# A change to a kernel

A Trainium2 kernel in raw Bass for eight cores. Each change is traced through the code before it is run; then its result is given, and at the end why.

## The inputs

The reference program's inputs, by name, type and shape, before any split over the cores:

~~~text
x: float32 [16, 256, 128]
ctx_1024: float32 [16, 64, 128]
mask_BxS2_bf0: bool [16, 64]
mask_BxS2_bk0: bool [16, 64]
g_xattn: float32 [2]
g_ffn: float32 [2]
L0_xattn_Wq: float32 [128, 128]
L0_xattn_bq: float32 [128]
L0_xattn_Wk: float32 [128, 128]
L0_xattn_bk: float32 [128]
L0_xattn_Wv: float32 [128, 128]
L0_xattn_bv: float32 [128]
L0_xattn_Wo: float32 [128, 128]
L0_xattn_bo: float32 [128]
L0_ffn_router_w: float32 [128, 4]
L0_ffn_router_b: float32 [4]
L0_ffn_w1: float32 [4, 128, 512]
L0_ffn_w3: float32 [4, 128, 512]
L0_ffn_w2: float32 [4, 512, 128]
L1_xattn_ln_x_w: float32 [128]
L1_xattn_ln_x_b: float32 [128]
L1_xattn_ln_l_w: float32 [128]
L1_xattn_ln_l_b: float32 [128]
L1_xattn_Wq: float32 [128, 512]
L1_xattn_Wkv: float32 [128, 1024]
L1_xattn_q_scale: float32 [64]
L1_xattn_k_scale: float32 [64]
L1_xattn_Wo: float32 [512, 128]
L1_xattn_ln_o_w: float32 [128]
L1_xattn_ln_o_b: float32 [128]
L1_ffn_Wg: float32 [8, 128]
L1_ffn_routing_bias: float32 [8]
L1_ffn_W1: float32 [8, 341, 128]
L1_ffn_W2: float32 [8, 341, 128]
L1_ffn_W3: float32 [8, 128, 341]
L1_ffn_Ws1: float32 [341, 128]
L1_ffn_Ws2: float32 [341, 128]
L1_ffn_Ws3: float32 [128, 341]
~~~

## The kernel

This version passes the check below. Parts that the changes do not touch are left out, as marked.

~~~python
from contextlib import ExitStack
import concourse.bass as bass
import numpy as np
from concourse import mybir
F32 = mybir.dt.float32
F32R = mybir.dt.float32r
I32 = mybir.dt.int32
U8 = mybir.dt.uint8
ACT = mybir.ActivationFunctionType
ALU = mybir.AluOpType
AX = mybir.AxisListType
P = 128
NCORES = 8
NB, NT, NCTX = 16 // NCORES, 256, 64
TOK, CTX = NB * NT, NB * NCTX
TILES = TOK // P
# ... lines 17 to 19 left out
KEYS = NT + NCTX
F0, F1 = 512, 341
E0, K0, E1, K1 = 4, 2, 8, 4
QPOS = NT - NCTX
NEG = -float(np.finfo(np.float32).max)
BARRED = -2.0 ** 100
LN_EPS = 1e-5
MAGIC = 0x5F3759DF
COLS = ["bq", "bq_swap", "bk", "bk_swap", "bv", "ln_l_w", "ln_l_b", "ln_x_w", "ln_x_b", "q_scale", "k_scale"]
ROWS = {"router_b": E0, "routing_bias": E1, "ln_o_w": P, "ln_o_b": P, "g": 4}
ROW_AT, _n = {}, 0
for _k, _w in ROWS.items():
    ROW_AT[_k] = (_n, _n + _w)
    _n += _w
NROWS = _n
class Layer:
# ... lines 36 to 43 left out
        self.units = -(-self.hidden // P)
# ... lines 45 to 61 left out
    def cols(self):
        return 2 * self.hidden + self.units * P
    def at(self, u):
# ... lines 65 to 73 left out
L0 = Layer("f0", E0, F0, E0, K0, 2)
L1 = Layer("f1", E1 + 1, F1, E1, K1, 3)
SEL_AT = {L0.name: 0, L1.name: len(L0.patterns) * P}
SEL_COLS = (len(L0.patterns) + len(L1.patterns)) * P
SEL_ROWS = P
WA_COLS = 3 * INNER
# ... lines 80 to 84 left out
W0_PIECES, WA_PIECES, W1_PIECES = by_units(L0, W0_UNITS), pieces(WA_COLS, WA_COLS // 2), by_units(L1, W1_UNITS)
W0_EARLY, W0_NEXT, W1_IN_L0 = 10, 2, 5
def constants():
    inv = (1.0 / np.float32(10000.0) ** (np.arange(0, C0, 2, dtype=np.float32) / C0)).astype(np.float32)
    t = np.arange(NT, dtype=np.float32)[:, None] * inv[None, :]
    cos = np.repeat(np.cos(t), 2, axis=1)
    sin = np.repeat(np.sin(t), 2, axis=1)
    sin[:, ::2] *= -1.0
    cos, sin = (np.tile(a, (1, H0)).T.astype(np.float32) for a in (cos, sin))
    scale = np.float32(C0 ** -0.5)
    rope = np.concatenate([cos[:, :NCTX], sin[:, :NCTX], cos[:, QPOS:] * scale, sin[:, QPOS:] * scale], 1)
    eye = np.eye(P, dtype=np.float32)
    p = np.arange(P)
    head_of = (p[:, None] // C0 % 4 == np.arange(4)[None, :]).astype(np.float32)
    vsel = (p[:, None] // 64 + 2 * (np.arange(64)[None, :] // 32) == np.arange(64)[None, :] % 32 // C0).astype(np.float32)
    barred = (np.arange(NCTX)[None, :] > p[:, None] % 64).astype(np.float32)
    tri0, tri1 = (np.tile(np.tril(np.ones((n, n), np.float32), -1).reshape(1, n * n), (P, 1)) for n in (E0, E1))
    sel = np.zeros((SEL_ROWS, SEL_COLS), np.float32)
    for L in (L0, L1):
# ... lines 104 to 114 stand in the diff
    wq, wk = a["L0_xattn_Wq"], a["L0_xattn_Wk"]
    both = lambda v: np.tile(v, P // C1)
    colv = {"bq": a["L0_xattn_bq"], "bq_swap": a["L0_xattn_bq"][swap], "bk": a["L0_xattn_bk"],
            "bk_swap": a["L0_xattn_bk"][swap], "bv": a["L0_xattn_bv"], "ln_l_w": a["L1_xattn_ln_l_w"],
            "ln_l_b": a["L1_xattn_ln_l_b"], "ln_x_w": a["L1_xattn_ln_x_w"], "ln_x_b": a["L1_xattn_ln_x_b"],
            "q_scale": both(a["L1_xattn_q_scale"]), "k_scale": both(a["L1_xattn_k_scale"])}
    rowv = {"router_b": a["L0_ffn_router_b"],
            "routing_bias": a["L1_ffn_routing_bias"], "ln_o_w": a["L1_xattn_ln_o_w"], "ln_o_b": a["L1_xattn_ln_o_b"],
            "g": np.concatenate([a["g_xattn"], a["g_ffn"]])}
    pad, keep = a["mask_BxS2_bf0"], a["mask_BxS2_bk0"]
    cat9 = lambda shared, w: np.concatenate([shared[None], w])
    def ffn(L, up, gate, down):
        e, h = (np.array(v) for v in zip(*L.order))
        rows = np.zeros((L.units * P, P), np.float32)
        rows[:L.hidden] = down[e, h]
        ups, gates = up[e, :, h].T, gate[e, :, h].T
# ... lines 131 to 148 stand in the diff
        "w1": ffn(L1, n1(1), n1(2), n1(3)),
    }
def build(nc, ins, out):
    ctx = ExitStack()
    ds = bass.ds
    with ctx:
        def sb(name, shape, dt=F32, scope=ctx):
            return scope.enter_context(nc.sbuf_tensor(name, shape, dt))
        def sem(name):
# ... lines 158 to 172 stand in the diff
        rs, nmr = sb("rs", [P, 3, TILES]), sb("nmr", [P, TILES])
        xn = sb("xn", [P, TILES, P])
        ctx_hi, ctx_lo = (sb(n, [P, CTX], F32R) for n in ("ctx_hi", "ctx_lo"))
        warm = sb("warm", [P, 1])
        g2 = sb("g2", [P, TILES, P], F32R)
# ... lines 178 to 195 left out
        w0_raw, w0_lo, w0_hi = split_weights("w0", L0.cols, scope_b)
        scope_b.close()
        scope_a = ExitStack()
        ctxr = sb("ctxr", [P, P], scope=scope_a)
        ctx_stat, ctx_mv = sb("ctx_stat", [P, 6], scope=scope_a), sb("ctx_mv", [P, 2], scope=scope_a)
# ... lines 201 to 210 stand in the diff
        sred = sb("sred", [P, H0], scope=scope_a)
        pT = sb("pT", [P, 8, P], scope=scope_a)
        per_sum = sb("per_sum", [P, NB, NCTX], scope=scope_a)
        om_rows = sb("om_rows", [P, NB, P], scope=scope_a)
        oT = sb("oT", [P, NB, P], scope=scope_a)
# ... lines 216 to 232 left out
        c_stat, c_mv = sb("c_stat", [P, 2, 6], scope=scope_c), sb("c_mv", [P, 2, 2], scope=scope_c)
        qks = sb("qks", [P, 1], scope=scope_c)
        lno = sb("lno", [P, 2, P], scope=scope_c)
# ... lines 236 to 268 stand in the diff
        c_setup, c_xn, c_t, c_lat32, c_hi, c_lo, c_proj, c_qk, c_sq, c_ss, c_v, c_rq, c_kcn, c_kn, c_turned, c_tq, c_tk = (
            sem(n) for n in (
                "c_setup", "c_rows", "c_rows_turned", "c_lat32", "c_kv_hi", "c_kv_lo", "c_projected", "c_qk_read",
                "c_squares", "c_sums", "c_values_read", "c_norms", "c_ctx_keys_normed", "c_keys_normed", "c_qk_turned", "c_qT", "c_kT"))
        c_s, c_sm, c_nb, c_exp, c_rd, c_pn, c_pt, c_p0, c_p1, c_p2, c_pv, c_o, c_y, c_yd, c_x = (sem(n) for n in (
            "c_scores", "c_masked", "c_bias", "c_exp", "c_sum_reciprocals", "c_p_normed", "c_p_turned", "c_pT0",
            "c_pT1", "c_pT2", "c_pv", "c_oT", "c_y", "c_y_read", "c_x"))
        class FfnSems:
            def __init__(self, L):
                self.rows, self.turned, self.x_hi, self.x_lo, self.logits, self.shifted, self.gate_exp, self.gates, \
                    self.gates_turned, self.gT, self.up, self.silu, self.h, self.gated, self.hi, self.lo, self.down, \
                    self.spread, self.y_read, self.y_turned, self.x = (sem(f"{L.name}_{n}") for n in (
# ... lines 281 to 293 left out
        WORK = START + RAMP + [w for both in BESIDE_SLOT.values() for part in both for w in part] + END
# ... lines 295 to 313 left out
        def beside(m):
            return BESIDE_SLOT.get(m, ([], []))
        block = ctx.enter_context(nc.Block())
        @block.sync
        def _(sp):
# ... lines 319 to 332 stand in the diff
                sp.dma_start(w1_raw[:, at:at + width], ins["w1"][:, at:at + width]).then_inc(w1_loaded[n], 16)
            rows_out = out.rearrange("(t p) d -> p t d", p=P)
            for b in range(NB):
# ... lines 336 to 342 stand in the diff
                return pool.tensor_tensor(lo[:, at:at + width], raw[:, at:at + width],
                                          hi[:, at:at + width].bitcast(F32), ALU.subtract)
            def w1_lo_part(u):
                pool.wait_ge(w1_hi_made, u + 1)
                lo_part(w1_raw, w1_hi, w1_lo, L1.at(u), L1.unit_cols(u)).then_inc(w1_lo_made, 1)
            def h_low(L, u):
                S, w = S_OF[L.name], L.width[u]
                if u >= HS_BUFS:
                    pool.wait_ge(S.down, u - HS_BUFS + 1)
                pool.wait_ge(S.hi, u + 1)
                pool.tensor_tensor(h_lo[0:w, u % HS_BUFS, :], h32[0:w, u % H_BUFS, :],
                                   h_hi[0:w, u % HS_BUFS, :].bitcast(F32), ALU.subtract).then_inc(S.lo, 1)
            def p_normed(m, t):
                pool.wait_ge(c_rd, 2 * m + t + 1)
                for it in (2 * t, 2 * t + 1):
                    p = sc[:, m % 3, it, :]
                    ins_ = pool.tensor_tensor(p, p, smalls[m % 3][:, 3, it:it + 1].to_broadcast([P, KEYS]), ALU.mult)
                ins_.then_inc(c_pn, 1)
            def w0_lo_part(u):
                pool.wait_ge(w0_hi_made, u + 1)
                lo_part(w0_raw, w0_hi, w0_lo, L0.at(u), L0.unit_cols(u)).then_inc(w0_lo_made, 1)
# ... lines 364 to 379 stand in the diff
                    pool.tensor_tensor(ctx_lo[:, :], ctx32[:, :], ctx_hi[:, :].bitcast(F32), ALU.subtract)\
                        .then_inc(c_clo, 1)
                w0_lo_part(u)
            pool.wait_ge(S_OF[L0.name].rows, 1)
# ... lines 384 to 396 stand in the diff
            pool.wait_ge(c_rq, 1)
            keys = kc32[:, :].rearrange("p (h c) -> p h c", h=H1)
            pool.tensor_tensor(keys, keys, rqb[:, 1, 0:H1].unsqueeze(2).to_broadcast([P, H1, C1]), ALU.mult)\
# ... lines 400 to 403 left out
                for u in rest[m * len(rest) // SLOTS:(m + 1) * len(rest) // SLOTS]:
                    w1_lo_part(u)
            for u in range(L1.units):
# ... lines 407 to 446 stand in the diff
                        mm = pe.matmul(bank[1 + g][64 * b:64 * b + 64, 0:256], qT[32 * g:32 * g + 32, b, :],
# ... lines 448 to 463 stand in the diff
                    for h in (2 * g, 2 * g + 1):
                        mm = pe.transpose(bank[5 + h // 4][:, (h % 4) * P:(h % 4 + 1) * P],
# ... lines 466 to 471 stand in the diff
                    pe.wait_ge(done, 1)
                    for h in range(4 * k, 4 * k + 4):
                        i, o = divmod(h, 2)
                        mm = pe.matmul(bank[7][32 * i:32 * i + 32, 256:384], C("vsel")[:, 32 * o:32 * o + 32], pT[:, h, :],
                                       start=(o == 0), stop=(o == 1))
                    mm.then_inc(a_sum, 1)
                    for i in (2 * k, 2 * k + 1):
                        for b in range(NB):
                            for o in range(2):
# ... lines 481 to 493 stand in the diff
                for to, w0 in ((bank[1], INNER), (bank[2], 2 * INNER)):
                    for q, (xt, wt) in enumerate(((ctx_hi, wa_hi), (ctx_hi, wa_lo), (ctx_lo, wa_hi))):
                        mm = pe.matmul(to[:, :], xt[:, :], wt[:, w0:w0 + INNER], start=(q == 0), stop=(q == 2))
                    mm.then_inc(c_kvc, 1)
            def ffn(L, w_hi, w_lo, split_done):
# ... lines 499 to 526 left out
                def down(u):
                    w, at = L.width[u], L.at(u) + 2 * L.width[u]
# ... lines 529 to 535 left out
                if L is L0:
                    pe.wait_ge(a_rows, 1)
                pe.wait_ge(S.rows, 1)
# ... lines 539 to 542 left out
                for u in range(L.units):
                    up(u)
                    if u == GATES_IN:
                        pe.wait_ge(S.gates, 1)
                        for t in range(TILES):
                            mm = pe.transpose(bank[X_BANK][:, t * P:(t + 1) * P], g2[:, t, :].bitcast(F32), eye[:, :])
                        mm.then_inc(S.gates_turned, 1)
                    for v in range(L.units):
                        if L.down_slot(v) == u:
# ... lines 552 to 557 stand in the diff
                        at = SEL_AT[L.name] + p * P
                        pe.matmul(bank[G_BANKS[p % 2]][:, :], sel[:, at:at + P], gT[:, :], start=True,
                                  stop=True).then_inc(S.spread, 1)
                for v in range(L.units):
# ... lines 562 to 567 left out
            def c_work(w):
                n, to = WORK.index(w), bank_of(w)
# ... lines 570 to 594 left out
                else:
                    if w[0] == "tq":
                        pe.wait_ge(c_qk, QK_TILES.index(("p", "q", 2 * b + 1)) + 1)
# ... lines 598 to 605 left out
            def c_scores(m, t):
                b, g = divmod(m, 4)
                pe.wait_ge(c_tq, TQ.index(("tq", b, g // 2 * 2)) + 1)
                pe.wait_ge(c_tk, TK.index(("tk", b, g // 2 * 2)) + 1)
# ... lines 610 to 615 left out
            def c_turn_p(m, kt):
# ... lines 617 to 621 left out
                at = kt * P if kt < 2 or b == 0 else KEYS - P
                r = P if kt < 2 or b == 1 else NCTX
                for it in range(4):
                    t, half = divmod(it, 2)
                    to = half * NT + t * P
                    mm = pe.transpose(bank[PT_BANKS[kt]][0:r, to:to + P], sc[:, m % 3, it, at:at + r], eye[:, :])
                mm.then_inc(c_pt, 1)
            def c_values(m):
# ... lines 630 to 632 left out
                pe.wait_ge(c_v, V_TILES.index(("p", "v", 2 * b + 1)) + 1)
# ... lines 634 to 644 left out
            def pass_c():
# ... lines 646 to 658 left out
                for m in range(SLOTS):
                    first, second = beside(m)
# ... lines 661 to 668 left out
                    if m + AHEAD < SLOTS:
                        c_scores(m + AHEAD, 1)
                    c_values(m)
# ... lines 672 to 684 stand in the diff
            keep_clock_up(4)
            ffn(L1, w1_hi, w1_lo, lambda u: pe.wait_ge(w1_lo_made, u + 1))
        @block.scalar
        def _(act):
            def hi_part(raw, hi, at, width):
                return act.copy(hi[:, at:at + width], raw[:, at:at + width])
            def w0_hi_part(u):
                act.wait_ge(w0_loaded[u // W0_UNITS], 16)
                hi_part(w0_raw, w0_hi, L0.at(u), L0.unit_cols(u)).then_inc(w0_hi_made, 1)
            def w1_hi_part(u):
                act.wait_ge(w1_loaded[u // W1_UNITS], 16)
                hi_part(w1_raw, w1_hi, L1.at(u), L1.unit_cols(u)).then_inc(w1_hi_made, 1)
# ... lines 697 to 719 stand in the diff
                act.wait_ge(a_mean, 2)
                act.copy(om_rows[:, :, :], omT[:, :].unsqueeze(2).to_broadcast([P, NB, P])).then_inc(a_om, 1)
                act.wait_ge(c_c32, 1)
                act.copy(ctx_hi[:, :], ctx32[:, :]).then_inc(c_chi, 1)
                for g in range(4):
# ... lines 725 to 734 stand in the diff
                    ins_ = act.activation(xn[:, t, :], x[:, t, :], ACT.Identity, scale=rs[:, 1, t:t + 1],
                                          bias=nmr[:, t:t + 1])
                ins_.then_inc(a_rows, 1)
            def c_context_in():
# ... lines 739 to 742 left out
                act.copy(vc32[:, :], bank[2][:, :]).then_inc(c_vc, 1)
            def ffn(L):
# ... lines 745 to 751 left out
                def h_high(u):
# ... lines 753 to 758 left out
                    act.copy(h_hi[0:w, u % HS_BUFS, :], h32[0:w, u % H_BUFS, :]).then_inc(S.hi, 1)
                act.wait_ge(S.turned, 1)
                act.copy(xs_hi[:, :], bank[X_BANK][:, :]).then_inc(S.x_hi, 1)
# ... lines 762 to 766 left out
                act.activation(gex[:, :, 0:E], lgd[:, :, 0:E], ACT.Exp).then_inc(S.gate_exp, 1)
                for u in range(L.units):
                    silu(u)
                    if u == GATES_IN:
                        act.wait_ge(S.gates_turned, 1)
                        act.copy(gT[:, :], bank[X_BANK][:, :]).then_inc(S.gT, 1)
# ... lines 773 to 784 left out
                act.wait_ge(S.down, L.units)
                act.copy(acc[:, :], bank[Y_BANK][:, :]).then_inc(S.y_read, 1)
            def c_inputs():
                act.wait_ge(c_t, 1)
                for to, done in ((kv_hi, c_hi), (lat32, c_lat32)):
                    act.activation(to[:, :], bank[7][:, :], ACT.Identity, scale=col("ln_l_w"),
                                   bias=col("ln_l_b")).then_inc(done, 1)
            def c_work(w):
                from_ = bank_of(w)
                if w[0] == "p":
                    _, kind, t = w
                    act.wait_ge(c_proj, PROJECTED.index(w) + 1)
                    if kind == "v":
                        act.copy(v32[:, t, :], from_[:, :]).then_inc(c_v, 1)
                        return
                    n = QK_TILES.index(w)
                    act.copy((q32 if kind == "q" else k32)[:, t, :], from_[:, :]).then_inc(c_qk, 1)
# ... lines 802 to 808 left out
                act.wait_ge(c_turned, TURNS.index(w) + 1)
                if w[0] == "tq":
                    act.copy(qcT[:, b, c:c + 2, :].rearrange("p a b -> p (a b)"), from_[:, :]).then_inc(c_tq, 1)
                elif w[0] == "tc":
                    for k in range(NB):
                        ins_ = act.activation(kcT[:, k, :, NT:KEYS],
                                              from_[:, :].rearrange("p (c j) -> p c j", c=4)[:, :, k * NCTX:(k + 1) * NCTX],
                                              ACT.Copy, scale=qks[:, 0:1])
                    ins_.then_inc(c_tk, 1)
                else:
                    act.activation(kcT[:, b, c:c + 2, 0:NT], from_[:, :].rearrange("p (c j) -> p c j", c=2), ACT.Copy,
                                   scale=qks[:, 0:1]).then_inc(c_tk, 1)
            def c_exps(m, t):
# ... lines 822 to 824 left out
                for it in (2 * t, 2 * t + 1):
                    s_ = sc[:, m % 3, it, :]
                    at = (1 + 4 * b + t) * H1 + 2 * g + it % 2
                    ins_ = act.activation(s_, s_, ACT.Exp, scale=rqb[:, 1, at:at + 1], bias=small[:, 1, it:it + 1],
                                          accum_out=small[:, 2, it:it + 1])
                ins_.then_inc(c_exp, 1)
            def c_p_in(m):
# ... lines 832 to 835 left out
                act.copy(pcT[:, m % 2, 0, :], bank[PT_BANKS[0]][:, :]).then_inc(c_p0, 1)
                if m >= MIDDLE_BY_ACT:
                    act.wait_ge(c_pt, 3 * m + 2)
                    act.copy(pcT[:, m % 2, 1, :], bank[PT_BANKS[1]][:, :]).then_inc(c_p1, 1)
                act.wait_ge(c_pt, 3 * m + 3)
                part = slice(NCTX * b, NCTX * (b + 1))
                act.copy(pcT[part, m % 2, 2, :], bank[PT_BANKS[2]][part, :]).then_inc(c_p2, 1)
            def c_o_in(m):
                b, g = divmod(m, 4)
                act.wait_ge(c_pv, m + 1)
                act.copy(ocT[:, b, g, :], bank[4][:, 0:NT]).then_inc(c_o, 1)
            def pass_c():
# ... lines 848 to 857 left out
                for m in range(SLOTS):
                    first, second = beside(m)
# ... lines 860 to 874 left out
        def _(dve):
            done = [0]
            def link(ins_):
                done[0] += 1
                ins_.then_inc(own, 1)
                dve.wait_ge(own, done[0])
# ... lines 881 to 898 left out
            def row_stats(tiles):
                for t in tiles:
                    ins_ = dve.bn_stats(stat[:, t, :], tile(t))
                link(ins_)
                for t in tiles:
                    ins_ = dve.bn_aggr(mv[:, t, :], stat[:, t, :])
                link(ins_)
            def rows_in(tiles, mul=1.0, add=LN_EPS):
                some = range(TILES)[tiles]
                r = rsqrt(mv[:, tiles, 1], len(some), mul, add)
                for i, t in enumerate(some):
                    ins_ = dve.tensor_scalar(xn[:, t, :], tile(t), mv[:, t, 0:1], r[:, i:i + 1], ALU.subtract, ALU.mult)
                return ins_
            def a_add(product, t):
                xs = x[:, :, :].rearrange("p (b t) d -> p t b d", t=2)[:, t]
# ... lines 914 to 920 stand in the diff
                dve.wait_ge(ctx_loaded, 16)
                link(dve.bn_stats(stat[:, 2, :], ctxr[:, :]))
                for t in (1, 2, 3):
                    ins_ = dve.bn_aggr(mv[:, t, :], stat[:, t, :])
                link(ins_)
                r = rsqrt(mv[:, 1:4, 1], 3, at=1, buf=rs)
                for b in range(NB):
# ... lines 928 to 934 stand in the diff
                dve.scalar_tensor_tensor(out=kr, in0=b3(bank[6][:, 0:CTX]), scalar=col("bk"), in1=wide(C("cos_k"), NB),
                                         op0=ALU.add, op1=ALU.mult)
                link(dve.scalar_tensor_tensor(out=b3(ktmp[:, :]), in0=b3(bank[6][:, CTX:2 * CTX]), scalar=col("bk_swap"),
                                              in1=wide(C("sin_k"), NB), op0=ALU.add, op1=ALU.mult))
# ... lines 939 to 946 stand in the diff
                link(dve.scalar_tensor_tensor(out=qr2[:, :, :], in0=b3(bank[0][:, 384:512]), scalar=col("bq_swap"),
                                              in1=wide(C("sin_q"), NB), op0=ALU.add, op1=ALU.mult))
                dve.tensor_tensor(qT[:, :, :], qr1[:, :, :], qr2[:, :, :], ALU.add).then_inc(a_q, 1)
                dve.tensor_scalar(ctxr[:, :], ctxr[:, :], mv[:, 2, 0:1], r[:, 1:2], ALU.subtract, ALU.mult)\
                   .then_inc(c_cn, 1)
# ... lines 952 to 958 stand in the diff
                                  C("vsel").rearrange("p (o c) -> p o c", o=2).unsqueeze(1).to_broadcast([P, NB * 4, 2, 32]),
                                  ALU.mult).then_inc(a_vbd, 1)
                for g in range(4):
                    part = slice(4 * g, 4 * g + 4)
                    scores = bank[1 + g][:, 0:256].rearrange("p (h j) -> p h j", h=4)
                    dve.wait_ge(a_s, g + 1)
                    link(dve.tensor_reduce(sred[:, part], scores, AX.X, ALU.max))
# ... lines 966 to 974 stand in the diff
                dve.wait_ge(a_sum, 2)
                link(dve.reciprocal(per_sum[:, :, :].rearrange("p b j -> p (b j)"), bank[7][:, 256:384]))
                dve.wait_ge(a_pv, 1)
                dve.tensor_tensor(oT[:, :, P - NCTX:P], b3(bank[1][:, 0:P]), per_sum[:, :, :], ALU.mult).then_inc(a_oT, 1)
                dve.wait_ge(a_y, 1)
# ... lines 980 to 982 left out
                dve.scalar_tensor_tensor(out=nmr[:, :], in0=mv[:, :, 0], scalar=-1.0, in1=r, op0=ALU.mult, op1=ALU.mult)\
                   .then_inc(a_nmr, 1)
                for t in (1, 3):
                    ins_ = dve.tensor_scalar(xn[:, t, :], tile(t), mv[:, t, 0:1], r[:, t:t + 1], ALU.subtract, ALU.mult)
                ins_.then_inc(S_OF[L0.name].rows, 1)
            def ffn(L):
                S, E, G, sh = S_OF[L.name], L.E, L.gates, L.shared
                hot = ghot[:, :, sh:sh + E]
                def route():
# ... lines 992 to 994 left out
                    bias, tri = ("router_b", "tri0") if L is L0 else ("routing_bias", "tri1")
# ... lines 996 to 1021 left out
                def hidden(u):
# ... lines 1023 to 1028 left out
                    if L.pattern[u] is None:
                        ins_ = dve.scalar_tensor_tensor(out=h, in0=a, scalar=tg[0:w, L.g:L.g + 1], in1=b,
                                                        op0=ALU.mult, op1=ALU.mult)
                    else:
                        ins_ = dve.tensor_tensor(h, a, b, ALU.mult)
                    ins_.then_inc(S.h, 1)
                def gate(u):
# ... lines 1036 to 1041 left out
                    dve.tensor_tensor(h, h, bank[G_BANKS[p % 2]][0:w, :], ALU.mult).then_inc(S.gated, 1)
                if L is L1:
                    rows_in(slice(2, TILES)).then_inc(S.rows, 1)
# ... lines 1045 to 1054 left out
                for b in range(NB):
                    xs = x[:, 2 * b:2 * b + 2, :]
                    y = bank[X_BANK][:, b * NT:(b + 1) * NT].rearrange("p (t d) -> p t d", t=2)
                    dve.tensor_tensor(xs, y, xs, ALU.add).then_inc(S.x, 1)
# ... lines 1059 to 1078 left out
            def c_norms(b):
# ... lines 1080 to 1083 left out
                dve.wait_ge(c_qk, QK_TILES.index(("p", "k", 2 * b + 1)) + 1)
                for t in (2 * b, 2 * b + 1):
                    ins_ = scaled(k32[:, t, :], sum_at("k", t))
                ins_.then_inc(c_kn, 1)
            def c_masked(m, t):
# ... lines 1089 to 1092 left out
                for half in range(2):
                    it = 2 * t + half
                    dve.wait_ge(c_s, 4 * m + it + 1)
                    dve.tensor_tensor_reduce(sc[:, m % 3, it, :], bank[half][:, 0:KEYS], key_row[:, b, :], 1.0, NEG,
                                             ALU.add, ALU.max, small[:, 0, it:it + 1]).then_inc(c_sm, 1)
# ... lines 1098 to 1195 left out
    ins = {k: nc.dram_tensor(f"in_{k}", a.shape, mybir.dt.from_np(a.dtype), kind="ExternalInput").ap()
           for k, a in arrays[0].items()}
# ... lines 1198 to 1201 left out
~~~

## The check

Each version is built for the chip and then run in the instruction-level simulator with its race detector on. The run must end, and the outputs must be finite and agree with the reference within bounds. A version can fail by a data race, a semaphore race, a deadlock, NaN or inf, wrong values, a read of memory that it has not written, or a refusal by the build. The simulator fills memory that was never written with NaN and refuses most reads of bytes that still belong to an earlier tile.

## Change 1, to the kernel above

~~~diff
--- before.py
+++ after.py
@@ -104,11 +104,12 @@
         for n, owners in enumerate(L.patterns):
             for i, e in enumerate(owners):
                 sel[[e, L.gates + e], SEL_AT[L.name] + n * P + i] = 1.0
-    return {"eye": eye, "cst": np.ascontiguousarray(np.concatenate([rope, head_of, vsel, barred, tri0, tri1], 1)
-                                                    .astype(np.float32)), "sel": sel}
-CST = {"cos_k": (0, 64), "sin_k": (64, 128), "cos_q": (128, 192), "sin_q": (192, 256),
-       "head_of": (256, 260), "vsel": (260, 324), "barred": (324, 388), "tri0": (388, 404), "tri1": (404, 468)}
-NCST = CST["tri1"][1]
+    return {"eye": eye, "sel": sel, "first": [rope, head_of, barred], "later": [vsel, tri0, tri1]}
+FIRST = {"cos_k": (0, 64), "sin_k": (64, 128), "cos_q": (128, 192), "sin_q": (192, 256), "head_of": (256, 260),
+         "barred": (260, 324), "cols": (324, 324 + len(COLS)), "pad": (324 + len(COLS), 340 + len(COLS))}
+LATER = {"vsel": (0, 64), "tri0": (64, 80), "tri1": (80, 144), "rw": (144, 144 + E0 + E1),
+         "kmask": (156, 156 + NB * NCTX // 4), "rows": (156 + NB * NCTX // 4, 156 + NB * NCTX // 4 + NROWS)}
+NFIRST, NLATER = FIRST["pad"][1], LATER["rows"][1]
 def lay_out(a):
     swap = np.arange(P) ^ 1
     f = lambda *parts: np.ascontiguousarray(np.concatenate(parts, 1))
@@ -131,18 +132,20 @@
         return f(*(part for u in range(L.units) for part in (
             ups[:, u * P:u * P + L.width[u]], gates[:, u * P:u * P + L.width[u]], rows[u * P:(u + 1) * P])))
     n1 = lambda n: cat9(a[f"L1_ffn_Ws{n}"], a[f"L1_ffn_W{n}"]).transpose(0, 2, 1)
+    k = constants()
+    as_words = lambda mask: np.ascontiguousarray(mask).astype(np.uint8).view(np.float32)
     return {
         "x": a["x"].reshape(TOK, P),
         "ctxT": np.ascontiguousarray(a["ctx_1024"].reshape(CTX, P).T),
         "ctx": np.ascontiguousarray(a["ctx_1024"].reshape(CTX, P)),
         "wA": f(wq, wq[:, swap], wk, wk[:, swap], a["L0_xattn_Wv"], a["L0_xattn_Wo"]).reshape(P, 6, P),
-        **constants(),
-        "rows": np.ascontiguousarray(np.broadcast_to(np.concatenate([rowv[k] for k in ROWS])[None], (P, NROWS))),
-        "cols": np.ascontiguousarray(np.stack([colv[k] for k in COLS], 1)),
-        "line": np.concatenate([a["L0_xattn_bo"], a["L0_xattn_bv"], np.ones(P, np.float32)])[None].astype(np.float32),
-        "pad": np.ascontiguousarray(np.repeat(pad.reshape(NB, 1, NCTX), 64, 1).reshape(P, NCTX)),
-        "kmask": np.ascontiguousarray(np.broadcast_to(keep[None], (P, NB, NCTX))),
-        "rw": f(a["L0_ffn_router_w"], a["L1_ffn_Wg"].T),
+        "eye": k["eye"], "sel": k["sel"],
+        "first": f(*k["first"], np.stack([colv[c] for c in COLS], 1).astype(np.float32),
+                   as_words(np.repeat(pad.reshape(NB, 1, NCTX), 64, 1).reshape(P, NCTX))),
+        "later": f(*k["later"], a["L0_ffn_router_w"], a["L1_ffn_Wg"].T,
+                   as_words(np.broadcast_to(keep.reshape(1, NB * NCTX), (P, NB * NCTX))),
+                   np.broadcast_to(np.concatenate([rowv[n] for n in ROWS])[None], (P, NROWS))),
+        "line": np.concatenate([a["L0_xattn_bo"], np.ones(P, np.float32)])[None].astype(np.float32),
         "wo1": np.ascontiguousarray(a["L1_xattn_Wo"].reshape(4, P, P).transpose(1, 0, 2)),
         "w0": ffn(L0, a["L0_ffn_w1"], a["L0_ffn_w3"], a["L0_ffn_w2"]),
         "wa": f(a["L1_xattn_Wq"], a["L1_xattn_Wkv"]),
@@ -158,15 +161,11 @@
             return ctx.enter_context(nc.semaphore(name))
         x = sb("x_res", [P, TILES, P])
         eye = sb("eye", [P, P])
-        cst = sb("cst", [P, NCST])
+        first, later = sb("first", [P, NFIRST]), sb("later", [P, NLATER])
         sel = sb("sel", [SEL_ROWS, SEL_COLS], F32R)
-        rows = sb("rows", [P, NROWS])
-        cols = sb("cols", [P, len(COLS)])
-        rw = sb("rw", [P, E0 + E1])
+        eye_r = sb("eye_r", [P, P], F32R)
         rw_r = sb("rw_r", [P, 2 * (E0 + E1)], F32R)
         line = sb("line", [1, 3 * P])
-        pad = sb("pad", [P, NCTX], U8)
-        kmask = sb("kmask", [P, NB, NCTX], U8)
         wo1 = sb("wo1", [P, 4, P])
         tg = sb("tg", [P, 4])
         stat, mv = sb("stat", [P, TILES, 6]), sb("mv", [P, TILES, 2])
@@ -201,10 +200,12 @@
         ctx32, ctxT = sb("ctx32", [P, CTX], scope=scope_a), sb("ctxT", [P, CTX], scope=scope_a)
         wA = sb("wA", [P, 6, P], scope=scope_a)
         krope, ktmp = sb("krope", [P, CTX], scope=scope_a), sb("ktmp", [P, CTX], scope=scope_a)
-        mneg = sb("mneg", [P, NCTX], scope=scope_a)
+        barred = sb("barred", [P, NCTX], scope=scope_a)
+        mneg = sb("mneg", [P, NCTX], F32R, scope=scope_a)
         mctx, omT = sb("mctx", [P, NB], scope=scope_a), sb("omT", [P, NB], scope=scope_a)
         xqT = sb("xqT", [P, NB, NCTX], scope=scope_a)
         qr1, qr2, qT = (sb(n, [P, NB, NCTX], scope=scope_a) for n in ("qr1", "qr2", "qT"))
+        ctxdup = sb("ctxdup", [P, NB, 2, NCTX], scope=scope_a)
         vbd = sb("vbd", [P, NB * 4, 2, 32], scope=scope_a)
         kbd = sb("kbd", [P, NB, 4, NCTX], scope=scope_a)
         sm, pr = sb("sm", [P, H0, NCTX], scope=scope_a), sb("pr", [P, H0, NCTX], scope=scope_a)
@@ -236,33 +237,36 @@
         scope_c.close()
         bank = [ctx.enter_context(nc.psum_tensor(f"bank{i}", [P, 512], F32)) for i in range(8)]
         def C(name):
-            a, b = CST[name]
-            return cst[:, a:b]
+            a, b = FIRST.get(name) or LATER[name]
+            return (first if name in FIRST else later)[:, a:b]
         def col(name):
-            k = COLS.index(name)
-            return cols[:, k:k + 1]
+            k = FIRST["cols"][0] + COLS.index(name)
+            return first[:, k:k + 1]
         def row(name):
-            a, b = ROW_AT[name]
-            return rows[:, a:b]
+            a, b = (LATER["rows"][0] + v for v in ROW_AT[name])
+            return later[:, a:b]
+        pad, kmask = C("pad").bitcast(U8), C("kmask").bitcast(U8).rearrange("p (b j) -> p b j", b=NB)
+        rw = C("rw")
         def wide(ap, n):
             return ap.unsqueeze(1).to_broadcast([P, n, ap.shape[1]])
-        ctx_loaded, ctxT_loaded, eye_loaded, xq_loaded, xr_loaded, wq_loaded, wk_loaded, wvo_loaded, tables_loaded, \
-            line_loaded, rows_loaded, rw_loaded, late_loaded, sel_loaded, stored = (sem(n) for n in (
-                "ctx_loaded", "ctxT_loaded", "eye_loaded", "xq_loaded", "xr_loaded", "wq_loaded", "wk_loaded",
-                "wvo_loaded", "tables_loaded", "line_loaded", "rows_loaded", "rw_loaded", "late_loaded", "sel_loaded",
-                "stored"))
+        ctx_loaded, ctxT_loaded, eye_loaded, xq_loaded, xr_loaded, wqk_loaded, wvo_loaded, first_loaded, later_loaded, \
+            line_loaded, late_loaded, sel_loaded, stored = (sem(n) for n in (
+                "ctx_loaded", "ctxT_loaded", "eye_loaded", "xq_loaded", "xr_loaded", "wqk_loaded", "wvo_loaded",
+                "first_loaded", "later_loaded", "line_loaded", "late_loaded", "sel_loaded", "stored"))
         w0_loaded = [sem(f"w0_loaded_{i}") for i in range(len(W0_PIECES))]
         wa_loaded = [sem(f"wa_loaded_{i}") for i in range(len(WA_PIECES))]
         w1_loaded = [sem(f"w1_loaded_{i}") for i in range(len(W1_PIECES))]
         w0_hi_made, wa_hi_made, w1_hi_made = sem("w0_hi_made"), sem("wa_hi_made"), sem("w1_hi_made")
         w0_lo_made, wa_lo_made, w1_lo_made = (sem(n) for n in ("w0_lo_made", "wa_lo_made", "w1_lo_made"))
         rw_ready, gate_ready, own = sem("rw_ready"), sem("gate_ready"), sem("dve_own")
-        a_k, a_mctx, a_mean, a_om, a_early, a_xq, a_t, a_xqT, a_qp, a_vp, a_barred, a_q, a_vbd, a_s, a_sm, a_exp, \
-            a_pt, a_pT0, a_pT1, a_sum, a_pv, a_ou, a_oT, a_y, a_nmr, a_rows, pool_own = (sem(n) for n in (
-                "a_k_products", "a_ctx_sums", "a_mean_values", "a_uniform_rows", "a_early_products", "a_xq",
+        a_k, a_mctx, a_mean, a_om, a_xq, a_t, a_xqT, a_qp, a_vp, a_barred, a_q, a_vbd, a_s, a_sm, a_exp, \
+            a_pt, a_pT0, a_pT1, a_sum, a_pv, a_ou, a_oT, a_y, a_nmr, a_rows, pool_own, a_zero, a_ctxdup, a_eye_r, a_bv, a_line, \
+            a_bias = (sem(n) for n in (
+                "a_k_products", "a_ctx_sums", "a_mean_values", "a_uniform_rows", "a_xq",
                 "a_xq_turned", "a_xqT", "a_q_products", "a_v_products", "a_barred", "a_q", "a_vbd", "a_scores",
                 "a_shifted", "a_exp", "a_p_turned", "a_pT0", "a_pT1", "a_sums", "a_pv", "a_uniform_part", "a_oT", "a_y",
-                "a_row_means", "a_early_rows", "pool_own"))
+                "a_row_means", "a_early_rows", "pool_own", "a_zero", "a_ctxdup", "a_eye_r", "a_value_bias", "a_line",
+                "a_bias"))
         c_csq, c_cn, c_ct, c_c32, c_chi, c_clo, c_kvc, c_kc, c_vc = (sem(n) for n in (
             "c_ctx_squares", "c_ctx_rows", "c_ctx_turned", "c_ctx32", "c_ctx_hi", "c_ctx_lo", "c_ctx_products", "c_ctx_keys",
             "c_ctx_values"))
@@ -319,14 +323,15 @@
             rows_x = ins["x"].rearrange("(b t p) d -> p t b d", p=P, t=2)
             tiles_x = x[:, :, :].rearrange("p (b t) d -> p t b d", t=2)
             sp.dma_start(tiles_x[:, 1], rows_x[:, 1]).then_inc(xq_loaded, 16)
-            for at, loaded in ((0, wq_loaded), (2, wk_loaded), (4, wvo_loaded)):
-                sp.dma_start(wA[:, at:at + 2, :], ins["wA"][:, at:at + 2, :]).then_inc(loaded, 16)
-            sp.dma_start(rows[:, :], ins["rows"]).then_inc(rows_loaded, 16)
+            sp.dma_start(wA[:, 0:4, :], ins["wA"][:, 0:4, :]).then_inc(wqk_loaded, 16)
+            sp.wait_ge(wqk_loaded, 16)
+            sp.dma_start(wA[:, 4:6, :], ins["wA"][:, 4:6, :]).then_inc(wvo_loaded, 16)
+            sp.dma_start(line[:, 0:2 * P], ins["line"]).then_inc(line_loaded, 16)
             sp.dma_start(tiles_x[:, 0], rows_x[:, 0]).then_inc(xr_loaded, 16)
+            sp.dma_start(later[:, :], ins["later"]).then_inc(later_loaded, 16)
             for n, (at, width) in enumerate(W0_PIECES):
                 sp.dma_start(w0_raw[:, at:at + width], ins["w0"][:, at:at + width]).then_inc(w0_loaded[n], 16)
-            for dst, name in ((kmask[:, :, :], "kmask"), (wo1[:, :, :], "wo1")):
-                sp.dma_start(dst, ins[name]).then_inc(late_loaded, 16)
+            sp.dma_start(wo1[:, :, :], ins["wo1"]).then_inc(late_loaded, 16)
             for n, (at, width) in enumerate(WA_PIECES):
                 sp.dma_start(wa_raw[:, at:at + width], ins["wa"][:, at:at + width]).then_inc(wa_loaded[n], 16)
             for n, (at, width) in enumerate(W1_PIECES):
@@ -336,7 +341,6 @@
                 sp.wait_ge(S_OF[L1.name].x, b + 1)
                 sp.dma_start(rows_out[:, 2 * b:2 * b + 2, :], x[:, 2 * b:2 * b + 2, :]).then_inc(stored, 16)
             sp.wait_ge(stored, 16 * NB)
-        TABLES, LATE = 3 * 16, 2 * 16
         @block.gpsimd
         def _(pool):
             def lo_part(raw, hi, lo, at, width):
@@ -364,16 +368,24 @@
             def wa_lo_part(n):
                 pool.wait_ge(wa_hi_made, n + 1)
                 lo_part(wa_raw, wa_hi, wa_lo, *WA_PIECES[n]).then_inc(wa_lo_made, 1)
-            pool.dma_start(sel[:, :], ins["sel"]).then_inc(sel_loaded, 16)
-            pool.wait_ge(rw_loaded, 16)
+            pool.wait_ge(first_loaded, 16)
+            pool.tensor_copy(barred[:, :], pad).then_inc(pool_own, 1)
+            pool.wait_ge(pool_own, 1)
+            pool.tensor_tensor(barred[:, :], barred[:, :], C("barred"), ALU.add).then_inc(pool_own, 1)
+            pool.wait_ge(pool_own, 2)
+            pool.tensor_scalar(mneg[:, :], barred[:, :], 1.0, BARRED, ALU.min, ALU.mult).then_inc(a_barred, 1)
+            pool.wait_ge(eye_loaded, 16)
+            pool.tensor_copy(eye_r[:, :], eye[:, :]).then_inc(a_eye_r, 1)
+            pool.wait_ge(later_loaded, 16)
             for r0, c0, n in ((0, 0, E0), (2 * E0, E0, E1)):
                 pool.tensor_copy(rw_r[:, r0:r0 + n], rw[:, c0:c0 + n]).then_inc(pool_own, 1)
-            pool.wait_ge(pool_own, 2)
+            pool.wait_ge(pool_own, 4)
             for r0, c0, n in ((0, 0, E0), (2 * E0, E0, E1)):
                 ins_ = pool.tensor_tensor(rw_r[:, r0 + n:r0 + 2 * n], rw[:, c0:c0 + n],
                                           rw_r[:, r0:r0 + n].bitcast(F32), ALU.subtract)
             ins_.then_inc(rw_ready, 1)
             pool.wait_ge(a_q, 1)
+            pool.dma_start(sel[:, :], ins["sel"]).then_inc(sel_loaded, 16)
             for u in range(W0_EARLY):
                 if u == 5:
                     pool.wait_ge(c_chi, 1)
@@ -384,13 +396,12 @@
             for u in range(W0_EARLY, W0_EARLY + W0_NEXT):
                 w0_lo_part(u)
             pool.wait_ge(S_OF[L0.name].gates, 1)
-            h_low(L0, 0)
-            for u in range(1, L0.units):
-                if W0_EARLY + W0_NEXT + u // 2 < L0.units and u % 2:
-                    w0_lo_part(W0_EARLY + W0_NEXT + u // 2)
+            for u in range(W0_EARLY + W0_NEXT, L0.units):
+                w0_lo_part(u)
+            for n in range(len(WA_PIECES)):
+                wa_lo_part(n)
+            for u in range(L0.units):
                 h_low(L0, u)
-                if u in (8, 10):
-                    wa_lo_part(u // 2 - 4)
                 if u >= L0.units - W1_IN_L0:
                     w1_lo_part(u - L0.units + W1_IN_L0)
             rest = list(range(W1_IN_L0, L1.units))
@@ -407,40 +418,37 @@
                 h_low(L1, u)
         @block.tensor
         def _(pe):
-            def keep_clock_up(n, spare=wo1[:, :, :]):
+            def keep_clock_up(n, spare=wo1[:, :, :], to=0):
                 for _ in range(n):
-                    pe.matmul(bank[0][:, :], eye[:, :], spare.rearrange("p a b -> p (a b)"), start=True, stop=True)
+                    pe.matmul(bank[to][:, :], spare[:, 0, :], spare.rearrange("p a b -> p (a b)"), start=True, stop=True)
             def pass_a():
-                bo, bv, ones = (line[0:1, k * P:(k + 1) * P] for k in range(3))
+                bo, ones = line[:, 2 * P:3 * P], line[:, P:2 * P]
+                zeros = g2[:, :, :].bitcast(F32)
+                pe.wait_ge(a_zero, 1)
+                keep_clock_up(4, zeros)
                 pe.wait_ge(ctxT_loaded, 16)
-                pe.wait_ge(wk_loaded, 16)
+                pe.wait_ge(wqk_loaded, 16)
                 pe.matmul(bank[6][:, 0:CTX], wA[:, 2, :], ctxT[:, :], start=True, stop=True)
                 pe.matmul(bank[6][:, CTX:2 * CTX], wA[:, 3, :], ctxT[:, :], start=True, stop=True).then_inc(a_k, 1)
-                pe.wait_ge(eye_loaded, 16)
+                pe.wait_ge(a_barred, 1)
+                pe.wait_ge(a_eye_r, 1)
+                for g in range(4):
+                    pe.matmul(bank[1 + g][:, 0:256], eye_r[:, :], mneg[:, :].unsqueeze(1).to_broadcast([P, 4, NCTX]),
+                              start=True, stop=False, skip_group_check=True)
                 pe.wait_ge(a_xq, 1)
                 for b in range(NB):
                     mm = pe.transpose(bank[0][:, b * P:(b + 1) * P], xn[:, 2 * b + 1, :], eye[:, :])
                 mm.then_inc(a_t, 1)
-                pe.wait_ge(line_loaded, 16)
-                pe.wait_ge(wvo_loaded, 16)
-                for b in range(NB):
-                    for d in range(2):
-                        to = bank[7][64 * d:64 * d + 64, b * P:(b + 1) * P]
-                        pe.matmul(to, ctxT[:, b * NCTX:(b + 1) * NCTX], wA[:, 4, :], start=True, stop=False)
-                        mm = pe.matmul(to, ones[:, 0:NCTX], bv, start=False, stop=True)
-                mm.then_inc(a_vp, 1)
-                pe.wait_ge(wq_loaded, 16)
                 pe.wait_ge(a_xqT, 1)
                 qin = xqT[:, :, :].rearrange("p a b -> p (a b)")
                 pe.matmul(bank[0][:, 256:384], wA[:, 0, :], qin, start=True, stop=True)
                 pe.matmul(bank[0][:, 384:512], wA[:, 1, :], qin, start=True, stop=True).then_inc(a_qp, 1)
-                pe.wait_ge(a_barred, 1)
-                for g in range(4):
-                    for b in range(NB):
-                        half = slice(64 * b, 64 * b + 64)
-                        pe.matmul(bank[1 + g][half, 0:256], eye[half, half],
-                                  mneg[half, :].unsqueeze(1).to_broadcast([64, 4, NCTX]), start=True, stop=False,
-                                  skip_group_check=True)
+                pe.wait_ge(wvo_loaded, 16)
+                pe.wait_ge(a_ctxdup, 1)
+                for b in range(NB):
+                    mm = pe.matmul(bank[7][:, b * P:(b + 1) * P], ctxdup[:, b, :, :].rearrange("p a b -> p (a b)"),
+                                   wA[:, 4, :], start=True, stop=True)
+                mm.then_inc(a_vp, 1)
                 pe.wait_ge(a_q, 1)
                 for g in range(4):
                     for b in range(NB):
@@ -448,16 +456,17 @@
                                        kbd[32 * g:32 * g + 32, b, :, :].rearrange("p a b -> p (a b)"),
                                        start=False, stop=True, skip_group_check=True)
                     mm.then_inc(a_s, 1)
+                pe.matmul(bank[5][0:1, 128:256], col("bv"), wA[:, 5, :], start=True, stop=True).then_inc(a_bv, 1)
                 pe.wait_ge(a_mctx, 1)
-                pe.matmul(bank[5][:, 0:NB], wA[:, 4, :], mctx[:, :], start=True, stop=True).then_inc(a_mean, 1)
+                keep_clock_up(1, zeros)
+                pe.matmul(bank[0][:, 0:NB], wA[:, 4, :], mctx[:, :], start=True, stop=True).then_inc(a_mean, 1)
                 pe.wait_ge(c_cn, 1)
                 pe.transpose(bank[6][:, 256:256 + CTX], ctxr[:, :], eye[:, :]).then_inc(c_ct, 1)
                 pe.wait_ge(a_om, 1)
                 for b in range(NB):
-                    to = bank[0][:, b * P:(b + 1) * P]
-                    pe.matmul(to, om_rows[:, b, :], wA[:, 5, :], start=True, stop=False)
-                    mm = pe.matmul(to, ones, bo, start=False, stop=True)
-                mm.then_inc(a_early, 1)
+                    pe.matmul(bank[0][:, b * P:(b + 1) * P], om_rows[:, b, :], wA[:, 5, :], start=True, stop=True)
+                pe.wait_ge(a_line, 1)
+                pe.matmul(bank[0][:, 256:384], ones, bo, start=True, stop=True).then_inc(a_bias, 1)
                 pe.wait_ge(c_c32, 1)
                 for g in range(4):
                     pe.wait_ge(a_exp, g + 1)
@@ -466,6 +475,7 @@
                                           pr[:, 2 * h:2 * h + 2, :].rearrange("p a b -> p (a b)"), eye[:, :])
                     if g % 2:
                         mm.then_inc(a_pt, 1)
+                pe.wait_ge(later_loaded, 16)
                 pe.wait_ge(a_vbd, 1)
                 pe.wait_ge(a_sm, 4)
                 for k, done in ((0, a_pT0), (1, a_pT1)):
@@ -481,13 +491,10 @@
                                 mm = pe.matmul(bank[1][32 * i:32 * i + 32, 64 * b:64 * b + 64], vbd[:, 4 * b + i, o, :],
                                                pT[:, 2 * i + o, 64 * b:64 * b + 64], start=(o == 0), stop=(o == 1))
                 mm.then_inc(a_pv, 1)
+                pe.wait_ge(a_ou, 1)
+                pe.wait_ge(a_oT, 1)
                 for b in range(NB):
-                    to = bank[2][:, b * P:(b + 1) * P]
-                    pe.matmul(to, ones, bo, start=True, stop=False)
-                    if b == 0:
-                        pe.wait_ge(a_ou, 1)
-                        pe.wait_ge(a_oT, 1)
-                    mm = pe.matmul(to, oT[:, b, :], wA[:, 5, :], start=False, stop=True)
+                    mm = pe.matmul(bank[2][:, b * P:(b + 1) * P], oT[:, b, :], wA[:, 5, :], start=True, stop=True)
                 mm.then_inc(a_y, 1)
             def c_context():
                 pe.wait_ge(wa_lo_made, len(WA_PIECES))
@@ -552,6 +559,8 @@
                             down(v)
                     for p in L.spreads_at(u):
                         pe.wait_ge(S.gT, 1)
+                        if L is L0 and p == 0:
+                            pe.wait_ge(sel_loaded, 16)
                         if p >= len(G_BANKS):
                             last = max(v for v in L.gated if L.pattern[v] == p - len(G_BANKS))
                             pe.wait_ge(S.gated, L.gated_through(last))
@@ -672,13 +681,12 @@
                 for w in END:
                     c_work(w)
             pass_a()
-            keep_clock_up(3, wA[:, 0:4, :])
+            keep_clock_up(4, wA[:, 0:4, :])
             pe.wait_ge(rw_ready, 1)
-            pe.wait_ge(sel_loaded, 16)
             pe.wait_ge(c_clo, 1)
             ffn(L0, w0_hi, w0_lo, lambda u: pe.wait_ge(w0_lo_made, u + 1))
             c_context()
-            pe.wait_ge(late_loaded, LATE)
+            pe.wait_ge(late_loaded, 16)
             keep_clock_up(3)
             pass_c()
             pe.wait_ge(c_yd, NB)
@@ -697,23 +705,24 @@
             def pass_a():
                 act.dma_start(ctxT[:, :], ins["ctxT"]).then_inc(ctxT_loaded, 16)
                 act.dma_start(ctxr[:, :], ins["ctx"]).then_inc(ctx_loaded, 16)
+                act.dma_start(first[:, :], ins["first"]).then_inc(first_loaded, 16)
                 act.dma_start(eye[:, :], ins["eye"]).then_inc(eye_loaded, 16)
-                for dst, name in ((cst[:, :], "cst"), (cols[:, :], "cols"), (pad[:, :], "pad")):
-                    act.dma_start(dst, ins[name]).then_inc(tables_loaded, 16)
-                act.dma_start(line[:, :], ins["line"]).then_inc(line_loaded, 16)
-                act.dma_start(rw[:, :], ins["rw"]).then_inc(rw_loaded, 16)
+                act.wait_ge(a_zero, 1)
+                act.activation(warm[:, :], g2[:, 0, 0:1].bitcast(F32), ACT.Exp)
+                act.wait_ge(ctxT_loaded, 16)
+                for d in range(2):
+                    ins_ = act.copy(ctxdup[:, :, d, :], ctxT[:, :].rearrange("p (b j) -> p b j", b=NB))
+                ins_.then_inc(a_ctxdup, 1)
                 act.wait_ge(a_t, 1)
                 act.copy(xqT[:, :, :], bank[0][:, 0:256].rearrange("p (b j) -> p b j", b=NB)[:, :, P - NCTX:P])\
                    .then_inc(a_xqT, 1)
-                act.wait_ge(rows_loaded, 16)
+                act.wait_ge(later_loaded, 16)
                 act.activation(tg[:, :], row("g"), ACT.Tanh).then_inc(gate_ready, 1)
-                early = 5
-                for u in range(early):
+                hi_early = 5
+                for u in range(hi_early):
                     w0_hi_part(u)
-                act.wait_ge(tables_loaded, TABLES)
                 act.wait_ge(a_mean, 1)
-                act.activation(omT[:, :], bank[5][:, 0:NB], ACT.Identity, scale=1.0 / NCTX, bias=col("bv"))\
-                   .then_inc(a_mean, 1)
+                act.activation(omT[:, :], bank[0][:, 0:NB], ACT.Identity, scale=1.0 / NCTX).then_inc(a_mean, 1)
                 act.wait_ge(c_ct, 1)
                 act.activation(ctx32[:, :], bank[6][:, 256:256 + CTX], ACT.Identity, scale=col("ln_x_w"),
                                bias=col("ln_x_b")).then_inc(c_c32, 1)
@@ -725,10 +734,12 @@
                     part = slice(4 * g, 4 * g + 4)
                     act.wait_ge(a_sm, g + 1)
                     act.activation(pr[:, part, :], sm[:, part, :], ACT.Exp).then_inc(a_exp, 1)
+                    if g < 3:
+                        w0_hi_part(hi_early + g)
                 act.wait_ge(a_pt, 1)
                 act.copy(pT[:, 0:4, :].rearrange("p a b -> p (a b)"), bank[5][:, :]).then_inc(a_pT0, 1)
                 act.copy(oT[:, :, 0:P - NCTX], omT[:, :].unsqueeze(2).to_broadcast([P, NB, P - NCTX])).then_inc(a_ou, 1)
-                for u in range(early, L0.units):
+                for u in range(hi_early + 3, L0.units):
                     w0_hi_part(u)
                 act.wait_ge(a_nmr, 1)
                 for t in (0, 2):
@@ -914,7 +925,8 @@
                 return dve.scalar_tensor_tensor(out=xs, in0=product.rearrange("p (b d) -> p b d", b=NB),
                                                 scalar=tg[:, 0:1], in1=xs, op0=ALU.mult, op1=ALU.add)
             def pass_a():
-                link(dve.memset(g2[:, :, :].bitcast(F32), 0.0))
+                dve.memset(g2[:, :, :].bitcast(F32), 0.0).then_inc(a_zero, 1)
+                dve.wait_ge(a_zero, 1)
                 dve.wait_ge(xq_loaded, 16)
                 for t in (1, 3):
                     dve.bn_stats(stat[:, t, :], tile(t))
@@ -928,7 +940,7 @@
                     t = 2 * b + 1
                     ins_ = dve.tensor_scalar(xn[:, t, :], tile(t), mv[:, t, 0:1], r[:, t - 1:t], ALU.subtract, ALU.mult)
                 ins_.then_inc(a_xq, 1)
-                dve.wait_ge(tables_loaded, TABLES)
+                dve.wait_ge(first_loaded, 16)
                 dve.wait_ge(a_k, 1)
                 b3 = lambda a: a.rearrange("p (b j) -> p b j", j=NCTX)
                 kr = b3(krope[:, :])
@@ -939,8 +951,6 @@
                 link(dve.tensor_tensor(krope[:, :], krope[:, :], ktmp[:, :], ALU.add))
                 dve.tensor_tensor(kbd[:, :, :, :], kr.unsqueeze(2).to_broadcast([P, NB, 4, NCTX]),
                                   C("head_of").unsqueeze(1).unsqueeze(3).to_broadcast([P, NB, 4, NCTX]), ALU.mult)
-                link(dve.tensor_tensor(mneg[:, :], pad[:, :], C("barred"), ALU.max))
-                dve.tensor_scalar(mneg[:, :], mneg[:, :], BARRED, None, ALU.mult).then_inc(a_barred, 1)
                 dve.wait_ge(a_qp, 1)
                 dve.scalar_tensor_tensor(out=qr1[:, :, :], in0=b3(bank[0][:, 256:384]), scalar=col("bq"),
                                          in1=wide(C("cos_q"), NB), op0=ALU.add, op1=ALU.mult)
@@ -952,7 +962,11 @@
                 dve.wait_ge(ctxT_loaded, 16)
                 dve.tensor_reduce(mctx[:, :], ctxT[:, :].rearrange("p (b j) -> p b j", j=NCTX), AX.X, ALU.add)\
                    .then_inc(a_mctx, 1)
+                dve.wait_ge(a_bv, 1)
+                dve.wait_ge(line_loaded, 16)
+                dve.tensor_tensor(line[:, 2 * P:3 * P], bank[5][0:1, 128:256], line[:, 0:P], ALU.add).then_inc(a_line, 1)
                 dve.wait_ge(a_vp, 1)
+                dve.wait_ge(later_loaded, 16)
                 dve.tensor_tensor(vbd[:, :, :, :],
                                   bank[7][:, 0:256].rearrange("p (g c) -> p g c", c=32).unsqueeze(2)
                                   .to_broadcast([P, NB * 4, 2, 32]),
@@ -966,9 +980,11 @@
                     dve.tensor_tensor(sm[:, part, :], scores, sred[:, part].unsqueeze(2).to_broadcast([P, 4, NCTX]),
                                       ALU.subtract).then_inc(a_sm, 1)
                 dve.wait_ge(gate_ready, 1)
-                dve.wait_ge(a_early, 1)
+                dve.wait_ge(a_bias, 1)
                 dve.wait_ge(xr_loaded, 16)
                 link(a_add(bank[0][:, 0:256], 0))
+                link(dve.scalar_tensor_tensor(out=x[:, :, :], in0=wide(bank[0][:, 256:384], TILES), scalar=tg[:, 0:1],
+                                              in1=x[:, :, :], op0=ALU.mult, op1=ALU.add))
                 row_stats((0, 2))
                 dve.wait_ge(a_pt, 2)
                 dve.tensor_copy(pT[:, 4:8, :].rearrange("p a b -> p (a b)"), bank[6][:, :]).then_inc(a_pT1, 1)
~~~

### Trace

1. The diff in order.
   - Tables: `cst`, `rows`, `cols`, `rw`, `pad` and `kmask` fold into `first` and `later`. Masks travel as bytes viewed as float32, and `line` loses `bv`.
   - SBUF: `eye_r`, `barred` and `ctxdup` are new, and `mneg` becomes F32R.
   - Semaphores: load semaphores merge. `a_early` goes; `a_zero`, `a_ctxdup`, `a_eye_r`, `a_bv`, `a_line` and `a_bias` arrive.
   - Sync: `wqk_loaded` is waited on before `wvo`.
   - Pool: mask build, `eye_r`, `sel` load moved, low-part order changed.
   - PE: warm-up matmuls, one 128-row mask matmul per bank, value projection from `ctxdup`, bias through bank 5 and bank 0.
   - Scalar: loads, warm Exp, `ctxdup`, three early w0 parts.
   - Vector: `a_zero`, `line` sum, bias added to `x`.

2. Widths. `len(COLS)` is 11, so `cols` is 324 to 335, and `pad` 335 to 351: 340+11 = 351, 16 words, 64 bytes. `kmask` starts at 144+12 = 156, with 2*64/4 = 32 words, ending at 188. `rows` follows with 4+8+128+128+4 = 272 columns. The concatenated order of `first` is rope 256, head_of 4, barred 64, cols, pad. `later` is vsel 64, tri0 16, tri1 64, rw 12, kmask 32, rows 272. Both agree with the dictionaries. Inside `lay_out`, `k = constants()` precedes the comprehension `rowv[n] for n in ROWS`, which does not rebind `k`.

3. Do mask bytes meet a NaN check as float32? Bytes 0/1 form words such as 0x01010101, tiny normal or subnormal numbers, finite. DMA copies the bytes with equal dtypes. `as_words` receives last dims 64 and 128, divisible by 4, so the view is legal.

4. `line` is declared `[1, 3 * P]`. The load fills columns 0..255: bo, ones. DVE writes 256..383 from `bank[5][0:1,128:256]` plus `line[:, 0:P]`. PE reads `bo = line[:, 2P:3P]` after `a_line` and `ones` at P..2P. DVE waits on `line_loaded` before signalling `a_line`, so both reads are ordered.

5. Is the folded algebra right? Softmax rows sum to one, so adding bv to every value adds bv to the output; mean rows also. Thus the bias row is bv·Wo + bo. `col("bv")` [128,1] as stationary and `wA[:,5,:]` gives [1,128]. Then ones(1×128) by bo broadcasts to 128 partitions. DVE adds tg0 times this to all four tiles of `x`. Bank 0 256:384 is written after `a_om`, which follows the q reads.

6. Is `x` read before that addition? `a_add(bank[0][:, 0:256], 0)` requires `xr_loaded`; tiles 1 and 3 receive the bias before their later `a_add` from bank 2. `row_stats((0,2))` comes after the linked bias add. The earlier normalisation of tiles 1 and 3 precedes it on the same DVE queue and must use the original `x`. The `xn` reads finish before `a_xq`, whose chain leads to `a_bias`. Good.

7. Omitted bv on omT: omT is now mean·Wv with scale 1/64, and `oT[..., 0:64]` copies it. Every output row therefore lacks bv, and the bias supplies it once.

8. Bank 0 reuse. PE's warm-ups write bank 0 at start. Later `keep_clock_up(1, zeros)` writes all 512 columns after `a_mctx`. Who reads bank 0 then? DVE q reads end before `a_q`; Scalar's `xqT` copy ended before `a_xqT`. DVE signals `a_mctx` later. The mean matmul then writes columns 0:2; Scalar reads after `a_mean` 1. `act.wait_ge(a_mean, 1)` then increments itself to 2, and waits for 2. Next PE writes bank 0 after `a_om`, which follows omT's read. Closed. The trailing bias matmul in bank 0 against Scalar: no Scalar read remains there.

9. The spare shape: `g2` is [128,4,128]; `spare[:,0,:]` is 128 columns, moving 512. F32 zeros, written by DVE memset before `a_zero`. For `wA[:,0:4,:]` and `wo1`, the shapes match too. `wo1` is gated by `late_loaded` 16 with one DMA. At the end of pass A, four matmuls write bank 0; do the DVE reads of bank 0 finish? `a_y` only needs `a_ou`, `a_oT`. DVE's bias read is linked before `row_stats`, then pT1 copying, then `a_oT`; PE waits for `a_oT`. The reads are finished.

10. Bank 5. The bv matmul writes `bank[5][0:1,128:256]` with `start=True`. DVE reads after `a_bv`. PE transposes overwrite bank 5 (h 0..3) after `a_bias`' matmul, which waited on `a_line`. Ordered. Mean moved from bank 5 to bank 0, so Scalar's read does not collide there.

11. Banks 1–4. The identity-mask matmul uses `eye_r` and `mneg`, both F32R, written by Pool as F32R, after `a_barred` and `a_eye_r`. Output `[P,0:256]`, start sets bits over all quadrants. The old form used 64-row halves; with a full identity partition p gets mneg[p], the same. Score matmuls with F32 operands accumulate over 64-partition halves. -2^100 and 0 and 1 are exact at reduced precision. Mixed types in one accumulation share fp32 PSUM.

12. Pool mask: `pad` U8 to fp32, wait 1; add `barred`, wait 2; min 1 times BARRED. 1+1 clips to 1: equals max. `first_loaded` covers pad and the constant. The two `rw_r` copies raise `pool_own` to 4, waited as 4. Does a later left-out Pool wait count on `pool_own`? Visible uses end there; the next Pool lines on keys use other semaphores.

13. Loop ordering on Pool: `for u in range(12, L0.units): w0_lo_part(u)`, with L0.units = 16, then all `wa_lo_part`, then `h_low`. Does a cycle form? PE's L0 needs `S.lo` from `h_low`, delayed until `wa_hi_made` reaches 2. Who makes `wa_hi`? Scalar, in a left-out part of `ffn`. The printed Scalar lines show only that all w0 high parts are finished in `pass_a`. Where the wa high parts stand relative to the `silu` loop is not printed. If they came after units that depend on `h_low(L0, 0)`, a cycle would exist; no printed line establishes that, so the question stays open as a risk.

14. The rest of that loop: w0 low parts 12..15 stand behind Pool's wait on `gates` and then need `w0_hi_made`, whose 16 parts Scalar issues before `a_nmr`. `w1_lo_part` keeps its old position at u ≥ 11, so those waits fall as before. `S.lo` still increments in order 0..15, so PE's counts keep meaning.

15. Removed waits. PE no longer waits on `eye_loaded`; `a_eye_r` comes from Pool after its `eye_loaded` wait. `col("bv")` on PE is covered by `a_barred`, after Pool's `first_loaded`. Scalar's `col("ln_x_w")` read follows `c_ct`, from PE after `c_cn`, from DVE after `first_loaded`. `C("vsel")` on DVE and PE each follow a `later_loaded` wait, as does `row("g")` on Scalar. `kmask`, now in `later`, is read by DVE only after that wait. `sel` is waited on at the first L0 spread, and PE order covers later spreads.

16. Early waits for a cycle: Scalar needs `a_zero`, then `ctxT_loaded`, then PE's `a_t`. PE needs `a_barred` and `a_eye_r` from Pool, whose inputs are Scalar DMAs issued before any Scalar wait. DVE needs `a_bv`, after PE's `a_s`, which needs `a_q` already given. PE then needs `a_mctx` and `c_cn`, both issued before the `a_bv` wait. `a_om` needs `a_mean`, which is given. No cycle. The new `wqk_loaded` wait on Sync depends only on its own DMA.

17. Operand legality. Pool touches only SBUF. DVE's `line` sum takes one PSUM and one SBUF input, both at partition 0; the bias add likewise has a single PSUM tensor. `ctxdup[:, b]` is contiguous, 128 columns, with each copy of 64 tokens landing on partitions 0..63 and 64..127, as the former halves did. Growth is `eye_r` 512 bytes, `barred` 256 and `ctxdup` 1024, small.

18. Forecast: no printed fault. The riskiest new access is PE's overwrite of bank 0 by the zero warm-up and then the bias; `pe.wait_ge(a_mctx, 1)` and `pe.wait_ge(a_om, 1)` close it. The remaining doubt is the hidden position of the wa high parts, which would show as a deadlock. A pass is the likelier result.

Verdict before the run: it passes the check (chance of passing: 73 in 100).

### Result

The version passed the check.

## Why change 1 passed

A near version failed with a data race:

~~~text
PsumBankConflict: PSUM bank conflict (core 0): DVE READ(bank5) and the earlier PE WRITE(bank5) both use PSUM bank 5, partitions 0-31, and nothing orders them: the earlier instruction is PE instruction #28 and engine DVE is only synchronized with PE instructions through #25.
Prior Instruction I-392 :  PE Matmult out=[dt.float32@bank5_set:[[512, 128], [1, 512]]] in=[dt.float32@g2_set:[[512, 128], [1, 512]], dt.float32@g2_set:[[512, 128], [1, 128]]] start_tensor_calc=True stop_tensor_calc=True tile_size=(128, 128) tile_position=(0, 0) 
[cut]
~~~

From that version to this one (the hunks that bear on the fault; 3 others are left out):

~~~diff
--- before.py
+++ after.py
@@ -459,12 +459,11 @@
                 pe.matmul(bank[5][0:1, 128:256], col("bv"), wA[:, 5, :], start=True, stop=True).then_inc(a_bv, 1)
                 pe.wait_ge(a_mctx, 1)
-                pe.matmul(bank[7][:, 384:384 + NB], wA[:, 4, :], mctx[:, :], start=True, stop=True).then_inc(a_mean, 1)
+                keep_clock_up(1, zeros)
+                pe.matmul(bank[0][:, 0:NB], wA[:, 4, :], mctx[:, :], start=True, stop=True).then_inc(a_mean, 1)
                 pe.wait_ge(c_cn, 1)
                 pe.transpose(bank[6][:, 256:256 + CTX], ctxr[:, :], eye[:, :]).then_inc(c_ct, 1)
-                keep_clock_up(1, zeros, 5)
                 pe.wait_ge(a_om, 1)
                 for b in range(NB):
-                    mm = pe.matmul(bank[0][:, b * P:(b + 1) * P], om_rows[:, b, :], wA[:, 5, :], start=True, stop=True)
-                mm.then_inc(a_early, 1)
+                    pe.matmul(bank[0][:, b * P:(b + 1) * P], om_rows[:, b, :], wA[:, 5, :], start=True, stop=True)
                 pe.wait_ge(a_line, 1)
                 pe.matmul(bank[0][:, 256:384], ones, bo, start=True, stop=True).then_inc(a_bias, 1)
~~~

The place most easily broken is the clock warm-up that PE issues while DVE is still reading the bv·Wo row from bank 5. In this version `keep_clock_up(1, zeros)` uses its default `to=0`, so all 512 columns go to bank 0, right after `pe.wait_ge(a_mctx, 1)`. DVE raises `a_mctx` after its q reads of `bank[0]`, and Scalar's copy into `xqT` ended before `a_xqT`, so bank 0 has no open reader there. The mean matmul into `bank[0][:, 0:NB]` follows on PE, and the next PE writes to bank 0 come after `a_om`.

The near version issued `keep_clock_up(1, zeros, 5)` between the transpose that raises `c_ct` and `pe.wait_ge(a_om, 1)`. The message names that matmul, `g2_set` into `bank5_set`, as PE instruction #28, with DVE synchronised only through #25. The DVE read is that of `bank[5][0:1, 128:256]` in the `line` sum: by this version's count the matmul that raises `a_bv` is PE's 25th, and in the near version the mean matmul, the transpose and the warm-up follow as #26 to #28. The warm-up carries no increment. PE waits for `a_line` only later.

The rule is in the PSUM skill page and the message: two engines on one bank and quadrant need an order, whatever the columns. On a chip the overlap would raise a collision error or corrupt the read (not run).

The trace in hindsight. The forecast was right. Step 8 decided it, with step 10 for the bank 5 read.



Step 13 rested on left-out lines for the place of the wa high parts; the pass settles that no deadlock follows in the simulator. Step 12's doubt about later `pool_own` waits is settled likewise.

To carry over. When a filler matmul is added or moved, check that every other engine's read or write of its whole target bank is ordered before or after it, whichever columns that engine reads or writes.
